# A change to a kernel

A Trainium2 kernel in raw Bass. Each change is traced through the code before it is run; then its result is given, and at the end why.

## The inputs

From the reference program:

~~~python
kernel_name = 'mk_cond_resid_d4_seqx_r4_e2dbf8'
~~~

The reference program's inputs, by name, type and shape:

~~~text
x: float32 [64, 64, 512]
itok_B_1_198: int32 [64]
itok_Bx257_0_4111: int32 [64, 257]
itok_B_37_3939: int32 [64]
itok_B_0_15: int32 [64]
itok_B_0_6: int32 [64]
L0_cond_weights: float32 [200, 64, 64]
L1_cond_Wq: float32 [512, 512]
L1_cond_Wk: float32 [256, 512]
L1_cond_Wv: float32 [256, 512]
L1_cond_Wo: float32 [512, 512]
L1_cond_q_norm_scale: float32 [64]
L1_cond_k_norm_scale: float32 [64]
L1_cond_k_blocks: float32 [4112, 4, 16, 64]
L1_cond_v_blocks: float32 [4112, 4, 16, 64]
L2_cond_W: float32 [16, 512, 512]
L2_cond_b: float32 [16, 512]
L3_cond_W: float32 [512, 512]
L3_cond_A: float32 [8, 16, 512]
L3_cond_Bm: float32 [8, 512, 16]
L3_cond_scalings: float32 [8]
~~~

## The kernel

This version passes the check below. Parts that the changes do not touch are left out, as marked.

~~~python
from contextlib import ExitStack
import concourse.bass as bass
from concourse import mybir
F32 = mybir.dt.float32
I32 = mybir.dt.int32
F32R = mybir.dt.float32r
BF16 = mybir.dt.bfloat16
ALU = mybir.AluOpType
ACT = mybir.ActivationFunctionType
AXX = mybir.AxisListType.X
NB, T, D = 64, 64, 512
PAIRS = NB // 2
P = 128
KC = D // P
H, G, HD = 8, 4, 64
GP = G // 2
BLOCK, NBLK, NPOOL = 16, 257, 4112
# ... lines 18 to 20 left out
SLOTS = 21
SPAN = SLOTS * BLOCK
CH = SPAN // 3
NCH = 3
WSLOTS = 5
NW = NB * WSLOTS
SLOT_MAX = NBLK - SLOTS
RUNS, WRUNS = NBLK - SLOTS + 1, NBLK - WSLOTS + 1
MSPLIT = 512 // (2 * BLOCK)
A_MAX = (NBLK * BLOCK - T) - BLOCK * SLOT_MAX
MASKW = SPAN + A_MAX
# ... lines 32 to 38 left out
SPLACE = NB * SLOTS // 3
SPER = SLOTS // 3
SHIFTW = CH + (SPER - 1) * BLOCK
# ... lines 42 to 45 left out
class Pair:
    def __init__(self, i, par):
        self.i, self.par, self.n = i, par, i * 2 + par
    def move(self, by):
        return Pair(self.i + (self.par + by) // 2, (self.par + by) % 2)
def at(tile, per_tile, i):
    return tile * per_tile + (i + 1)
def wait(eng, sem, value):
    if isinstance(value, int) and value <= 0:
        return
    eng.wait_ge(sem, value)
def wait_all(eng, passed, *pairs):
    for sem, value in pairs:
        wait(eng, sem, value)
    eng.sem_inc(passed, 1)
# ... lines 61 to 65 left out
def build(nc, t, out):
    ctx = ExitStack()
    with ctx:
        def sb(name, shape, dt=F32):
            return ctx.enter_context(nc.sbuf_tensor(name, shape, dt))
        def sem(name):
            return ctx.enter_context(nc.semaphore(name))
        bank = [ctx.enter_context(nc.psum_tensor(f"bank{i}", [P, 512], F32)) for i in range(8)]
        x1_d = nc.dram_tensor("x1_scratch", [PAIRS, P, D], F32).ap()
        qt_d = nc.dram_tensor("qt_scratch", [PAIRS, P, D], F32).ap()
        kv_d = nc.dram_tensor("kv_scratch", [NB * T, KVW], F32).ap()
        tab_d = nc.dram_tensor("tab_scratch", [NB, SLOTS], F32).ap()
        tabw_d = nc.dram_tensor("tabw_scratch", [NB, WSLOTS], F32).ap()
        x_v = t["x"].rearrange("(n p) f -> n p f", p=P)
        kvd_v = kv_d.rearrange("(n p) f -> n p f", p=P)
        out_v = out.rearrange("(n p) f -> n p f", p=P)
        w0_v = t["w0"].rearrange("(s c) d -> s c d", c=T)
        w2_v = t["w2"].rearrange("(e p) f -> e p f", p=P)
        b2_v = t["b2"].unsqueeze(1).to_broadcast([E, T, D])
        ident = sb("ident", [P, P])
        mask = sb("mask", [P, MASKW])
        pm = sb("pm", [P, 1], I32)
        pmf = sb("pmf", [P, 1])
        idxT = sb("idxT", [CH, 2 * NCH, NB], I32)
        moff = sb("moff", [1, NB], I32)
        eid = sb("eid", [1, NB], I32)
        adapt = sb("adapt", [P, NB])
# ... lines 93 to 98 stand in the diff
        def late(tile, which):
            a, n = {"wo": (0, D), "w3": (KC * D, D), "a": (2 * KC * D, P), "b": (2 * KC * D + KC * P, D)}[which]
            k = 1 if which == "b" else KC
            return tile[:, a:a + k * n].rearrange("p (k n) -> p k n", k=k)
        s_const = sem("const_ready")
        s_small = sem("small_in")
        s_tabg = sem("page_numbers_in")
        s_posin = sem("positions_in")
        s_pass_pool = sem("pool_passed")
        s_pass_dve = sem("dve_passed")
        s_prep = sem("prep_step")
        s_wqkv = [sem(f"wqkv_in{k}") for k in range(KC)]
        s_wlate = sem("late_weights_in")
        s_tabout = sem("tables_out")
        s_tabin = sem("tables_back")
        s_cnt = sem("counts_ready")
        s_lw = sem("writers_ready")
        s_placed = sem("writers_placed")
        s_idx = sem("indices_ready")
# ... lines 118 to 123 left out
        s_wlh = sem("late_high")
        s_wl = sem("late_split")
# ... lines 126 to 134 left out
        s_xt = sem("x1t_ready")
        s_qps = sem("q_done")
        s_kvps = sem("kv_done")
        s_qe = sem("q_copied")
        s_kve = sem("kv_copied")
        s_var = sem("variance_ready")
        s_sd = sem("deviation_ready")
        s_rope = sem("rope_step")
        s_qr = sem("rotated_ready")
        s_kr = sem("keys_rotated")
        s_krl = sem("last_keys_rotated")
        s_qtp = sem("q_turned")
        s_qt = sem("qt_ready")
        s_x1o = sem("x1_out")
        s_qto = sem("qt_out")
        s_kvo = sem("kv_out")
# ... lines 151 to 156 stand in the diff
                return pa.enter_context(nc.sbuf_tensor(name, shape, dt))
            wlr = sa("wlr", [P, NWL])
            wqkv = wlr[:, 0:KC * 1024].rearrange("p (k n) -> p k n", k=KC)
            wqh = sa("wqh", [P, KC, 1024], F32R)
            wql = sa("wql", [P, KC, 1024], F32R)
            bd = sa("bd", [P, P])
            X = sa("X", [P, D])
            X1 = sa("X1", [P, D])
            XTH = sa("XTH", [P, KC, P], F32R)
            XTL = sa("XTL", [P, KC, P], F32R)
            QK = sa("QK", [P, H + G, HD])
            SQ = sa("SQ", [P, H + G, HD])
            RT = sa("RT", [P, H + G, HD])
            SW = sa("SW", [P, H + G, HD])
            KVR = sa("KVR", [P, KVW])
            QR = sa("QR", [P, H, HD])
# ... lines 173 to 177 left out
            tab1 = sa("tab1", [P, 2, PAIRS, HD])
            tab2 = sa("tab2", [P, 2, PAIRS, HD])
# ... lines 180 to 182 left out
            kvb = sa("kvb", [P, PAIRS], I32)
            cond = sa("cond", [1, NB], I32)
            pos = sa("pos", [P, PAIRS])
            trig = sa("trig", [P, 5, PAIRS, HD // 2])
            ang, tr, trk = trig[:, 0], trig[:, 1:3], trig[:, 3:5]
            kvi = sa("kvi", [NB, 1], I32)
            kvf = sa("kvf", [NB, 1])
            ti = sa("ti", [NB, 1], I32)
            si = sa("si", [NB, 1], I32)
            slot0 = sa("slot0", [NB, 1])
            slotw = sa("slotw", [NB, 1])
            rw = sa("rw", [NB, 1])
            kri = sa("kri", [1, NB], I32)
            krf = sa("krf", [1, NB])
            kr2 = sa("kr2", [1, NB], I32)
            kr3 = sa("kr3", [1, NB])
            i257 = sa("i257", [NB, NW], I32)
            f257 = sa("f257", [NB, NW])
            i80i = sa("i80i", [NB, WSLOTS * BLOCK], I32)
            u80 = sa("u80", [NB, WSLOTS * BLOCK])
# ... lines 203 to 210 stand in the diff
            mxi = sa("mxi", [NB, WSLOTS], I32)
            mxf = sa("mxf", [NB, WSLOTS])
            row21 = sa("row21", [NB, 1], I32)
# ... lines 214 to 220 stand in the diff
            mr = [shared[:, i * NB * SLOTS:(i + 1) * NB * SLOTS] for i in range(WSLOTS - 1)] + [mr_last[:, :]]
            tab21 = sa("tab21", [NB, SLOTS])
            tab5 = sa("tab5", [NB, WSLOTS])
            flat = trig[0:NB, :, :, :].rearrange("p a b c -> p (a b c)")
            phys = flat[:, 0:SPAN].rearrange("p (m u) -> p m u", u=BLOCK)
            none, some = (trig[0:CH, 3 + i, :, :].rearrange("p b c -> p (b c)")[:, 0:NCH * NB] for i in range(2))
            ew, twb = wlr[0:NB, 0:NW], wlr[0:NB, NW:2 * NW]
            trb = wlr[0:NB, 2 * NW:2 * NW + NB * SLOTS].rearrange("p (b s) -> p b s", s=SLOTS)
            adi = sa("adi", [P, NB], I32)
            adf = sa("adf", [P, NB])
            pni = sa("pni", [P, 1], I32)
            pns = sa("pns", [P, 1], I32)
# ... lines 233 to 239 stand in the diff
                for cut in cuts:
                    if cut + 1 - begin <= 2:
                        for p in range(begin, cut + 1):
                            body(p)
                    else:
                        with eng.Fori(begin, cut + 1) as p:
                            body(p)
                    begin = cut + 1
                    if cut in between:
                        between[cut]()
            def has_pair(q):
                return not isinstance(q, int) or 0 <= q < PAIRS
            def in_turn(*parts):
                def run():
                    for part in parts:
# ... lines 255 to 257 left out
            def is_last(p):
                return isinstance(p, int) and p == PAIRS - 1
            PREP = {}
            @block.vector
            def _(dve):
# ... lines 263 to 297 left out
                rest = angles(EARLY, PAIRS)
# ... lines 299 to 307 left out
                def indices():
# ... lines 309 to 323 left out
                    step(v.scalar_tensor_tensor(rw[:, :], slotw[:, :], -float(BLOCK), kvf[:, :], ALU.mult, ALU.add))
                    yield
                    step(v.scalar_tensor_tensor(krf[:, :], kr3[:, :], float(BLOCK), krf[:, :], ALU.mult, ALU.subtract))
                    yield
                    step(v.tensor_scalar(moff[:, :], krf[:, :], float(A_MAX), None, ALU.add))
                    yield
                    step(v.tensor_copy(f257[:, :], i257[:, :]))
                    step(v.tensor_copy(shift[:, :], shiftf[:, :]))
# ... lines 332 to 344 left out
                    step(v.scalar_tensor_tensor(v80[:, :], u80[:, :], float(T), v80[:, :], ALU.is_lt, ALU.mult))
# ... lines 346 to 348 left out
                    step(v.tensor_copy(v80b[:, :], v80[:, :]))
                    yield
                    by_slot = v80[:, :].rearrange("p (a b) -> p a b", a=WSLOTS)
                    step(v.tensor_scalar(c80[:, :, 0, :], by_slot, pmf[0:NB, 0:1], None, ALU.mult))
                    yield
                    step(v.scalar_tensor_tensor(c80[:, :, 1, :], u80[:, :].rearrange("p (a b) -> p a b", a=WSLOTS),
# ... lines 355 to 361 left out
                    for i in range(WSLOTS):
# ... lines 363 to 367 left out
                    for i in range(WSLOTS):
# ... lines 369 to 373 left out
                    beaten = bank[5][0:NB, 0:WSLOTS * BLOCK].rearrange("p (a b) -> p a b", a=WSLOTS)
                    for part in range(2):
                        step(v.scalar_tensor_tensor(uc[:, :, part, 0:BLOCK], beaten, 0.0, c80[:, :, part, :],
                                                    ALU.is_equal, ALU.mult), "uc")
                    yield
                    io = f257[:, 0:BLOCK].unsqueeze(1).to_broadcast([NB, SLOTS, BLOCK])
                    step(v.scalar_tensor_tensor(phys[:, :, :], tab21[:, :].unsqueeze(2).to_broadcast([NB, SLOTS, BLOCK]),
                                                float(BLOCK), io, ALU.mult, ALU.add))
                    yield
                    for n_ in range(3):
                        dve.wait_ge(s_lw, n_ + 1)
                        step(v.tensor_copy(parts[:, n_ * SPLACE:(n_ + 1) * SPLACE], bank[5 + n_][0:NB, 0:SPLACE]), "parts")
                    yield
                    dve.wait_ge(s_placed, 1)
                    lw, old = (bank[k][0:CH, 0:NCH * NB] for k in (5, 6))
# ... lines 389 to 391 left out
                    step(v.scalar_tensor_tensor(idxT[:, NCH:2 * NCH, :].rearrange("p c b -> p (c b)"), lw, -1.0, none,
                                                ALU.add, ALU.add))
                    v.tensor_tensor(idxT[:, 0:NCH, :].rearrange("p c b -> p (c b)"), old, some, ALU.add
                                    ).then_inc(s_idx, 1)
# ... lines 396 to 404 left out
                def first(q):
                    dve.wait_ge(s_xin, at(q, 16, 15))
                    dve.wait_ge(s_l0, at(q, 1, 0))
                    wait(dve, s_x1o, 16 * q)
# ... lines 409 to 416 left out
                def rotated(p, a, b, q, which):
                    dst, tab = ((RT, tab1), (SW, tab2))[which - 1]
                    v.tensor_tensor(dst[:, a:b, :], QK[:, a:b, :],
                                    tab[:, q, bass.ds(p, 1), :].to_broadcast([P, b - a, HD]),
# ... lines 421 to 423 left out
                def keys_then_queries(p):
                    hh, done = HD // 2, R * p
                    dve.wait_ge(s_kve, p + 1)
                    dve.wait_ge(s_x1o, 16 * PAIRS)
                    dve.wait_ge(s_xtp, PAIRS)
# ... lines 429 to 462 left out
                def body(p):
# ... lines 464 to 471 left out
                    if has_pair(p + 1) and not (isinstance(p, int) and p == 0):
# ... lines 473 to 518 left out
                def late_low(i):
                    def run():
                        dve.wait_ge(s_wlh, i + 1)
                        part = slice(i * 1024, (i + 1) * 1024)
                        split(wlh[:, part], wll[:, part], wlr[:, part]).then_inc(s_wl, 1)
# ... lines 524 to 527 left out
                between.update({7: more_tables(EARLY, 12), 9: more_tables(12, 16), 12: more_tables(16, 20),
                                13: more_tables(20, 24), 14: more_tables(24, 28), 22: more_tables(28, PAIRS)})
# ... lines 530 to 536 left out
            @block.sync
            def _(sp):
                sp.dma_start(cond[:, :], t["cond"].rearrange("(o b) -> o b", o=1)).then_inc(s_cond, 16)
                sp.dma_start(X[:, :], x_v[0]).then_inc(s_xin, 16)
                def blocks(q):
                    numbers = [sp.value_load(cond[0:1, bass.ds(q * 2 + half, 1)], min_val=0, max_val=S0 - 1)
                               for half in range(2)]
                    wait(sp, s_l0, q)
                    for half, number in enumerate(numbers):
                        part = slice(half * T, (half + 1) * T)
                        sp.dma_start(bd[part, part], w0_v[bass.ds(number, 1)]).then_inc(s_bd, 16)
# ... lines 548 to 550 left out
                sp.dma_start(kvb[0:T, :], t["kv2"][0, :].partition_broadcast(T)).then_inc(s_posin, 16)
                sp.dma_start(kvb[T:P, :], t["kv2"][1, :].partition_broadcast(T)).then_inc(s_posin, 16)
# ... lines 553 to 566 left out
                sp.dma_start(x1_d[0], X1[:, :]).then_inc(s_x1o, 16)
                def store_qt(q):
                    sp.wait_ge(s_qt, at(q, 1, 0))
                    sp.dma_start(qt_d[bass.ds(q, 1)], QT[:, :, :, :].rearrange("p b c t -> p (b c t)")
                                 ).then_inc(s_qto, 16)
                def body(p):
                    if has_pair(p + 2):
                        blocks(p + 2)
                    if has_pair(p + 1):
                        sp.wait_ge(s_x1, at(p + 1, 1, 0))
                        sp.dma_start(x1_d[bass.ds(p + 1, 1)], X1[:, :]).then_inc(s_x1o, 16)
                    if has_pair(p + 2):
                        sp.dma_start(X[:, :], x_v[bass.ds(p + 2, 1)]).then_inc(s_xin, 16)
                    if has_pair(p - 2) and not is_last(p - 1):
                        store_qt(p - 2)
                    if has_pair(p - 1):
# ... lines 583 to 588 left out
                        sp.dma_start(kvd_v[bass.ds(p - 1, 1)], rows[:, :]).then_inc(s_kvo, 16)
                    if is_last(p - 1):
                        store_qt(p - 2)
                def tables_out():
                    sp.wait_ge(s_prep, PREP["tables"])
                    sp.dma_start(tab_d, tab21[:, :]).then_inc(s_tabout, 16)
                    sp.dma_start(tabw_d, tab5[:, :]).then_inc(s_tabout, 16)
                def tables_in():
                    sp.wait_ge(s_tabout, 32)
                    sp.dma_start(twb[:, :], tabw_d.rearrange("b s -> (b s)").partition_broadcast(NB)
                                 ).then_inc(s_tabin, 16)
                    sp.dma_start(trb[:, :, :].rearrange("p b s -> p (b s)"),
                                 tab_d.rearrange("b s -> (b s)").partition_broadcast(NB)).then_inc(s_tabin, 16)
                def late_weights(*loads):
                    def run():
                        sp.wait_ge(s_lw, 3)
# ... lines 605 to 612 stand in the diff
                    24: late_weights((late(wlr, "w3"), t["w3T"].rearrange("(k p) n -> p k n", p=P))),
                    25: late_weights((late(wlr, "a"), t["aT"].rearrange("(k p) n -> p k n", p=P)),
                                     (late(wlr, "b")[:, 0, :], t["bT"]))})
                store_qt(PAIRS - 1)
                sp.wait_ge(s_x1o, 16 * PAIRS)
                sp.wait_ge(s_kvo, 16 * PAIRS)
            @block.gpsimd
            def _(pool):
                made = [0]
                def make(ins):
                    made[0] += 1
                    ins.then_inc(s_const, 1)
                    pool.wait_ge(s_const, made[0])
                def counting(tile, step, base, up):
                    make(nc.gpsimd.iota(tile, pattern=[[step, tile.shape[1]]], base=base, channel_multiplier=up))
                counting(pm[0:T, :], 0, 0, 1)
                counting(pm[T:P, :], 0, 0, 1)
# ... lines 630 to 634 left out
                for tile, step, base, up in ((i257[:, :], 1, 0, 0),
                                             (i80i[:, :], 1, 0, 0), (bco[:, :], 0, 1, T), (mxi[:, :], 1, 0, WSLOTS),
                                             (pni[:, :], 0, 0, 1)):
                    counting(tile, step, base, up)
                make(nc.gpsimd.memset(mask[:, :], 0.0))
                make(nc.gpsimd.memset(uc[:, :, :, :], 0.0))
                make(nc.gpsimd.memset(shiftf[:, :], 0.0))
                for h, value in enumerate((float(T), 1.0)):
                    m = shiftf[2 * BLOCK * h:2 * BLOCK * (h + 1), :]
                    make(nc.gpsimd.affine_select(out=m, in_=m, compare_op=ALU.not_equal, fill=value,
                                                 base=(SPER - 1) * BLOCK, pattern=[[-1, SHIFTW]], channel_multiplier=1))
                for j in range(2):
                    m = mask[T * j:T * (j + 1), :]
                    make(nc.gpsimd.affine_select(out=m, in_=m, compare_op=ALU.is_ge, fill=NEG, base=A_MAX,
                                                 pattern=[[-1, MASKW]], channel_multiplier=1))
                    make(nc.gpsimd.affine_select(out=m, in_=m, compare_op=ALU.is_ge, fill=NEG,
                                                 base=WINDOW - 1 - A_MAX, pattern=[[1, MASKW]],
                                                 channel_multiplier=-1))
                assert made[0] == N_CONST
                def body(p):
# ... lines 655 to 664 left out
                    wait(pool, s_kvo, 16 * p)
# ... lines 666 to 671 left out
                def pages():
                    pool.wait_ge(s_prep, PREP["rows"])
                    for out_, table, rows, runs in ((tabi21, "tab21", row21, RUNS), (tabi5, "tab5", row5, WRUNS)):
                        pool.indirect_dma_start(
                            out=out_[:, :], out_offset=None, in_=t[table],
                            in_offset=bass.IndirectOffsetOnAxis(ap=rows[:, 0:1], axis=0),
                            bounds_check=NB * runs - 1, oob_is_err=False).then_inc(s_tabg, 16)
                def first_rows(b, c):
                    def run():
                        if c == 0:
                            pool.wait_ge(s_idx, 1)
# ... lines 683 to 685 left out
                        a = (b * NCH + c) * KVW
                        pool.indirect_dma_start(
                            out=KVE[:, a:a + KVW], out_offset=None, in_=t["pool"],
                            in_offset=bass.IndirectOffsetOnAxis(ap=idxs_e[:, b, c:c + 1], axis=0),
                            bounds_check=NPOOL * BLOCK - 1, oob_is_err=False).then_inc(s_old_e[b][c], 16)
                    return run
                early = {25: first_rows(0, 0), 26: in_turn(first_rows(0, 1), first_rows(0, 2))}
                early.update({27 + c: first_rows(1, c) for c in range(NCH)})
                bodies(pool, body, {9: pages} | early)
                pool.wait_ge(s_kvo, 16 * PAIRS)
                for c in range(NCH):
                    pool.wait_ge(s_old_e[0][c], 16)
                    pool.indirect_dma_start(
                        out=KVE[:, c * KVW:(c + 1) * KVW], out_offset=None, in_=kv_d,
                        in_offset=bass.IndirectOffsetOnAxis(ap=idxs_e[:, 0, NCH + c:NCH + c + 1], axis=0),
                        bounds_check=NB * T - 1, oob_is_err=False).then_inc(s_new_e[0], 16)
            @block.scalar
            def _(act):
# ... lines 704 to 727 left out
                def keys_then_queries(p):
# ... lines 729 to 733 left out
                    act.wait_ge(s_x1, PAIRS)
# ... lines 735 to 740 left out
                    act.wait_ge(s_qto, 16 * (p - 1))
                    act.wait_ge(s_qtp, p)
                    copy(QT[:, :, :, :].rearrange("p b c t -> p c b t"),
                         bank[4][:, :].rearrange("p (c b t) -> p c b t", c=KC, b=2)).then_inc(s_qt, 1)
                    act.wait_ge(s_var, p + 2)
                    nc.scalar.activation(sd[:, 0:H], var[:, 0:H], ACT.Sqrt).then_inc(s_sd, 1)
                def body(p):
# ... lines 748 to 759 left out
                    if has_pair(p - 1):
                        wait(act, s_qto, 16 * (p - 1))
                        act.wait_ge(s_qtp, at(p - 1, 1, 0))
                        copy(QT[:, :, :, :].rearrange("p b c t -> p c b t"),
                             bank[4][:, :].rearrange("p (c b t) -> p c b t", c=KC, b=2)).then_inc(s_qt, 1)
                    if has_pair(p):
                        act.wait_ge(s_var, at(p, 1, 0))
                        nc.scalar.activation(sd[:, :], var[:, :], ACT.Sqrt).then_inc(s_sd, 1)
                        wait(act, s_kvo, 16 * p)
                        copy(KVR[:, G * HD:KVW], bank[3][:, G * HD:KVW]).then_inc(s_ve, 1)
                bodies(act, body, {6: lambda: sines(2, EARLY, PAIRS)} |
                       {26: in_turn(late_high(0), late_high(1))} | {p: late_high(p - 25) for p in (27, 28, 29)})
            @block.tensor
            def _(pe):
                mm = nc.tensor.matmul
                def counts():
                    pe.wait_ge(s_prep, PREP["later"])
                    for i2 in range(WSLOTS):
                        for i in range(WSLOTS):
                            last = mm(bank[5][0:NB, i2 * BLOCK:(i2 + 1) * BLOCK],
                                      later[:, i, :].rearrange("p (b s) -> p b s", s=WSLOTS)[:, :, i2],
                                      v80b[:, i * BLOCK:(i + 1) * BLOCK], start=(i == 0), stop=(i == WSLOTS - 1))
                    last.then_inc(s_cnt, 1)
                def writers():
                    pe.wait_ge(s_prep, PREP["uc"])
                    for n in range(3):
                        for i in range(WSLOTS):
                            last = mm(bank[5 + n][0:NB, 0:SPLACE], uc[:, i, :, :].rearrange("p h u -> p (h u)"),
                                      mr[i][:, n * SPLACE:(n + 1) * SPLACE],
                                      start=(i == 0), stop=(i == WSLOTS - 1))
                        last.then_inc(s_lw, 1)
                def placed():
                    pe.wait_ge(s_prep, PREP["parts"])
                    by = parts[:, :].rearrange("p (b c j) -> p j c b", c=NCH, j=SPER)
                    out_ = bank[5][0:CH, 0:NCH * NB].rearrange("p (c b) -> p c b", c=NCH)
                    for j in range(SPER):
                        at_ = (SPER - 1 - j) * BLOCK
                        mm(out_, shift[:, at_:at_ + CH], by[:, j], start=(j == 0), stop=(j == SPER - 1))
                    flat_ = phys[:, :, :].rearrange("p a b -> p (a b)")
                    for c in range(NCH):
# ... lines 800 to 821 left out
                def body(p):
                    if has_pair(p):
# ... lines 824 to 827 left out
                        for k in range(KC):
                            if isinstance(p, int) and p == 0:
# ... lines 830 to 833 left out
                        if isinstance(p, int) and p in middle:
# ... lines 835 to 841 left out
                    if has_pair(p - 1):
                        pe.wait_ge(s_qr, at(p - 1, 1, 0))
                        wait(pe, s_qt, p - 1)
# ... lines 845 to 848 left out
                        last.then_inc(s_qtp, 1)
                def busy(n):
                    for _ in range(n):
                        mm(bank[6][:, 0:P], ident[:, :], ident[:, :], start=True, stop=True)
                pe.wait_ge(s_const, IDENT_MADE)
                busy(20)
                l0(0)
                busy(4)
                xt(0)
                busy(8)
                bodies(pe, body, {p: lambda: None for p in (18, 19, 20, 21, 22, 23)})
        pb = ExitStack()
        with pb:
            def sbt(name, shape, dt=F32):
                return pb.enter_context(nc.sbuf_tensor(name, shape, dt))
# ... lines 864 to 871 stand in the diff
            PT = [sbt(f"PT{i}", [CH, NCH, P]) for i in range(2)]
            OTH = sbt("OTH", [P, KC, 2, T], F32R)
            OTL = sbt("OTL", [P, KC, 2, T], F32R)
            mx = sbt("mx", [P, 8])
            nb = sbt("nb", [P, 8])
            rs = sbt("rs", [P, 8])
            rinv = sbt("rinv", [P, 8])
            W2 = [[sbt(f"W2{i}{b}", [P, KC * D]) for b in range(2)] for i in range(2)]
            XB1 = sbt("XB1", [P, D])
            XB2 = sbt("XB2", [P, D])
            XB3 = sbt("XB3", [P, D])
            BB = sbt("BB", [P, D])
            XBB = sbt("XBB", [P, D])
            XO = sbt("XO", [P, D])
            XT2 = sbt("XT2", [P, KC, 2, T])
            XTH3 = sbt("XTH3", [P, KC, P], F32R)
            XTL3 = sbt("XTL3", [P, KC, P], F32R)
            XAM = sbt("XAM", [P, 2, T])
# ... lines 890 to 899 stand in the diff
            s_ktp = sem("keys_turned")
            s_kt = sem("kt_ready")
            s_s = sem("scores_done")
            s_mx = sem("max_ready")
            s_m = sem("masked_ready")
            s_e = sem("probs_ready")
            s_ptp = sem("probs_turned")
            s_pt = sem("pt_ready")
            s_pv = sem("pv_done")
            s_rinv = sem("sums_inverted")
            s_pn = sem("probs_normalised")
            s_oth = sem("ot_high")
            s_ot = sem("ot_ready")
            s_o = sem("o_done")
            s_x2 = sem("x2_ready")
            s_x2p = sem("x2_turned")
            s_xt2 = sem("x2t_ready")
            s_bb = sem("bias_rows_in")
            s_xbb = sem("bias_added")
            s_l2 = sem("l2_done")
            s_x3 = sem("x3_ready")
            s_x3p = sem("x3_turned")
            s_xt3h = sem("x3t_high")
            s_xt3 = sem("x3t_ready")
            s_xa = sem("xa_done")
            s_xam = sem("xa_masked")
            s_xah = sem("xa_high")
# ... lines 927 to 933 stand in the diff
                with eng.Fori(2, PAIRS // 2 - 1) as i:
                    body(Pair(i, 0), True, True, True)
                    body(Pair(i, 1), True, True, True)
                for n in range(PAIRS - 2, PAIRS + 2):
                    body(Pair(n // 2, n % 2), n < PAIRS, n <= PAIRS, True)
            def last_dense(p):
                return isinstance(p, int) and p == PAIRS
            def last_pair(pr):
                return isinstance(pr.n, int) and pr.n == PAIRS - 1
            @block.gpsimd
            def _(pool):
                def places(pr, b):
                    k, n = 2 * pr.par + b, pr.n * 2 + b
                    wait_all(pool, s_pass_pool, (s_new[k], 16 * NCH * pr.i))
                    nc.gpsimd.tensor_copy(idxs[k][:, :], idxT[:, :, bass.ds(n, 1)].rearrange("p a o -> p (a o)")
                                          ).then_inc(s_reg[k], 1)
                def body(pr, attention, dense, adapted):
                    if not attention:
                        return
                    p = pr.n
                    def used(b):
                        return 8 * (p - 2) + 4 * (b + 1)
                    def held(b):
                        k = 2 * pr.par + b
                        wait_all(pool, s_pass_pool, (s_pv, used(b)), (s_reg[k], at(pr.i, 1, 0)))
                        for c in range(NCH):
                            pool.indirect_dma_start(
                                out=KV[k][:, c, :], out_offset=None, in_=t["pool"],
                                in_offset=bass.IndirectOffsetOnAxis(ap=idxs[k][:, c:c + 1], axis=0),
                                bounds_check=NPOOL * BLOCK - 1, oob_is_err=False).then_inc(s_old[k][c], 16)
                    def fresh(b):
                        k = 2 * pr.par + b
                        for c in range(NCH):
                            wait_all(pool, s_pass_pool, (s_old[k][c], at(pr.i, 16, 15)))
                            pool.indirect_dma_start(
                                out=KV[k][:, c, :], out_offset=None, in_=kv_d,
                                in_offset=bass.IndirectOffsetOnAxis(ap=idxs[k][:, NCH + c:NCH + c + 1], axis=0),
                                bounds_check=NB * T - 1, oob_is_err=False).then_inc(s_new[k], 16)
                    first = isinstance(p, int) and p == 0
                    if not first:
                        held(0)
                        places(pr, 1)
                        fresh(0)
                        held(1)
                    else:
                        fresh(1)
                    if not last_pair(pr):
                        places(pr.move(1), 0)
                    if not first:
                        fresh(1)
                bodies(pool, body)
            @block.sync
            def _(sp):
                def queries(pr):
                    wait(sp, s_s, 8 * (pr.n - 1))
                    sp.dma_start(QB[pr.par][:, :, :, :].rearrange("p b c t -> p (b c t)"),
                                 qt_d[bass.ds(pr.n, 1)]).then_inc(s_qin[pr.par], 16)
                def store(q):
                    sp.wait_ge(s_xo, at(q, 1, 0))
                    sp.dma_start(out_v[bass.ds(q, 1)], XO[:, :]).then_inc(s_ost, 16)
                def windows(pr):
                    for b in range(2):
                        k, n = 2 * pr.par + b, pr.n * 2 + b
# ... lines 997 to 1004 stand in the diff
                        ahead = pr.move(1 + b)
                        if not (isinstance(p, int) and ahead.n >= PAIRS):
                            for c in range(NCH):
                                wait(sp, s_old[2 * ahead.par + 1 - b][c], at(ahead.i, 16, 15))
                    def weights(b):
                        e = sp.value_load(eid[0:1, bass.ds(p * 2 + b, 1)], min_val=0, max_val=E - 1)
                        wait(sp, s_l2, p - 1)
                        landed(b)
                        sp.dma_start(W2[pr.par][b][:, :], w2_v[bass.ds(e, 1)]).then_inc(s_w2in[pr.par][b], 16)
                    def bias_rows():
                        numbers = [sp.value_load(eid[0:1, bass.ds(p * 2 + b, 1)], min_val=0, max_val=E - 1)
                                   for b in range(2)]
                        wait(sp, s_xbb, p)
                        for b, e in enumerate(numbers):
                            sp.dma_start(BB[b * T:(b + 1) * T, :], b2_v[bass.ds(e, 1)]).then_inc(s_bb, 16)
                    if isinstance(p, int) and p == 0:
                        sp.wait_ge(s_new[1], 16 * NCH)
                    if isinstance(p, int) and p == 0:
                        sp.wait_ge(s_qto, 16 * PAIRS)
# ... lines 1024 to 1029 stand in the diff
                        store(p - 2)
                    if not attention:
                        return
                    wait(sp, s_x2, p)
                    sp.dma_start(XB1[:, :], x1_d[bass.ds(p, 1)]).then_inc(s_x1in, 16)
                    bias_rows()
                    weights(1)
                bodies(sp, body)
                sp.wait_ge(s_ost, 16 * PAIRS)
            @block.scalar
            def _(act):
                def copy(dst, src):
                    return nc.scalar.activation(dst, src, ACT.Copy)
                def keys(pr, b, gp):
                    act.wait_ge(s_ktp, at(pr.n, 4, 2 * b + gp))
                    copy(KT[b][:, gp, :], bank[4][:, 0:SPAN]).then_inc(s_kt, 1)
                def exp(p, u):
                    act.wait_ge(s_m, at(p, 8, u))
                    wait(act, s_ptp, p * 8 + u - 1)
                    nc.scalar.activation(PR[u % 2][:, :], SM[u % 2][:, :], ACT.Exp, bias=nb[:, u:u + 1],
                                         scale=SCALE, accum_out=rs[:, u:u + 1]).then_inc(s_e, 1)
                def probs(p, u):
                    act.wait_ge(s_ptp, at(p, 8, u))
                    wait(act, s_pv, p * 8 + u - 1)
                    copy(PT[u % 2][:, :, :].rearrange("p c t -> p (c t)"),
                         bank[2 + u % 2][0:CH, 0:NCH * P]).then_inc(s_pt, 1)
                def heads(p, b):
                    act.wait_ge(s_pv, at(p, 8, 4 * b + 3))
                    wait(act, s_o, p)
                    copy(OTH[:, :, b, :], bank[5][:, 0:256].rearrange("p (c t) -> p c t", c=KC)).then_inc(s_oth, 1)
# ... lines 1060 to 1080 left out
                        act.wait_ge(s_x2p, at(q, 1, 0))
                        copy(XT2[:, :, :, :].rearrange("p k b t -> p (k b t)"), bank[7][:, :]).then_inc(s_xt2, 1)
                    if attention:
                        probs(p, 2)
                        probs(p, 3)
                        keys(pr, 1, 1)
                        exp(p, 4)
                        exp(p, 5)
                        heads(p, 0)
                        probs(p, 4)
                        probs(p, 5)
                        if not last_pair(pr):
                            keys(pr.move(1), 0, 0)
                        exp(p, 6)
                        exp(p, 7)
                keys(Pair(0, 0), 0, 0)
                bodies(act, body)
            @block.vector
            def _(dve):
                v = nc.vector
                def low(dst, exact, high):
                    return v.tensor_tensor(dst, exact, high.bitcast(F32), ALU.subtract)
                def masked(pr, u):
                    p, k = pr.n, 2 * pr.par + u // 4
                    wait_all(dve, s_pass_dve, (s_fm[k], at(pr.i, 16, 15)), (s_e, p * 8 + u - 1), (s_s, at(p, 8, u)))
                    v.tensor_tensor_reduce(out=SM[u % 2][:, :], in0=bank[u % 2][:, 0:SPAN], in1=FM[k][:, :],
                                           scale=1.0, scalar=-3e38, op0=ALU.add, op1=ALU.max,
                                           accum_out=mx[:, u:u + 1]).then_inc(s_mx, 1)
                    dve.wait_ge(s_mx, at(p, 8, u))
                    v.tensor_scalar(nb[:, u:u + 1], mx[:, u:u + 1], -SCALE, None, ALU.mult).then_inc(s_m, 1)
                def norm(p, j):
                    dve.wait_ge(s_e, at(p, 8, 2 * j + 1))
                    v.reciprocal(rinv[:, 2 * j:2 * j + 2], rs[:, 2 * j:2 * j + 2]).then_inc(s_rinv, 1)
                    dve.wait_ge(s_rinv, at(p, 4, j))
                    for g2 in range(2):
                        v.tensor_scalar(PR[g2][:, :], PR[g2][:, :], rinv[:, 2 * j + g2:2 * j + g2 + 1], None,
                                        ALU.mult).then_inc(s_pn, 1)
                def heads(p, b):
# ... lines 1119 to 1129 left out
                def body(pr, attention, dense, adapted):
# ... lines 1131 to 1142 left out
                    if adapted:
                        dve.wait_ge(s_xa, at(r, 1, 0))
                        v.tensor_tensor(XAM[:, :, :], bank[1 if last_dense(p) else 7][:, 0:P].rearrange("p (b t) -> p b t", b=2),
                                        adapt[:, bass.ds(r * 2, 2)].unsqueeze(2).to_broadcast([P, 2, T]),
# ... lines 1147 to 1168 left out
                    if dense:
                        dve.wait_ge(s_x2, at(q, 1, 0))
                        dve.wait_ge(s_bb, at(q, 32, 31))
                        wait(dve, s_x3, q)
                        v.tensor_tensor(XBB[:, :], XB2[:, :], BB[:, :], ALU.add).then_inc(s_xbb, 1)
                    if last_dense(p):
                        out_sum(r, 0)
                        dve.wait_ge(s_xo, r + 1)
                    if attention:
                        masked(pr, 6)
                        masked(pr, 7)
                    if dense:
                        dve.wait_ge(s_xbb, at(q, 1, 0))
                        x3(q)
                    if attention:
                        norm(p, 3)
                bodies(dve, body)
            @block.tensor
            def _(pe):
                mm = nc.tensor.matmul
                wo_h, wo_l, w3_h, w3_l = late(wlh, "wo"), late(wll, "wo"), late(wlh, "w3"), late(wll, "w3")
                a_h, a_l, b_h, b_l = late(wlh, "a"), late(wll, "a"), late(wlh, "b"), late(wll, "b")
                def turn_x(tile, s_done):
                    for k in range(KC):
                        last = nc.tensor.transpose(bank[7][:, k * P:(k + 1) * P], tile[:, k * P:(k + 1) * P],
                                                   ident[:, :])
                    last.then_inc(s_done, 1)
                def keys(pr, b, gp):
                    k = 2 * pr.par + b
                    wait(pe, s_kt, 4 * pr.n + 2 * b + gp)
                    if gp == 0:
                        pe.wait_ge(s_new[k], at(pr.i, 16 * NCH, 16 * NCH - 1))
                    for c in range(NCH):
                        last = nc.tensor.transpose(bank[4][:, c * CH:(c + 1) * CH],
                                                   KV[k][:, c, gp * P:(gp + 1) * P], ident[0:CH, 0:CH])
                    last.then_inc(s_ktp, 1)
                def scores(pr, j):
                    p, b, gp = pr.n, j // 2, j % 2
                    if j == 0:
                        pe.wait_ge(s_qin[pr.par], at(pr.i, 16, 15))
                    pe.wait_ge(s_kt, at(p, 4, j))
                    wait(pe, s_mx, p * 8 + 2 * j)
                    for g2 in range(2):
                        rows = slice(g2 * HD, (g2 + 1) * HD)
                        mm(bank[g2][:, 0:SPAN],
                           QB[pr.par][rows, b, 2 * gp:2 * gp + 2, :].rearrange("p c t -> p (c t)"),
                           KT[b][rows, gp, :], start=True, stop=True).then_inc(s_s, 1)
                def turn(p, u):
                    pe.wait_ge(s_pn, at(p, 8, u))
                    wait(pe, s_pt, p * 8 + u - 1)
                    for c in range(NCH):
# ... lines 1220 to 1222 left out
                def values(pr, j):
# ... lines 1224 to 1227 left out
                    for c in range(NCH):
                        for g2 in range(2):
                            g = 2 * gp + g2
                            last = mm(bank[5][g2 * HD:(g2 + 1) * HD, gp * P:(gp + 1) * P],
                                      KV[2 * pr.par + b][:, c, (G + g) * HD:(G + g + 1) * HD], PT[g2][:, c, :],
                                      start=(c == 0), stop=(c == NCH - 1))
                            if c == NCH - 1:
# ... lines 1235 to 1243 left out
                def expert(pr, a, b):
# ... lines 1245 to 1247 left out
                    for k in range(a, b):
                        for half in range(2):
                            if k == 0:
                                pe.wait_ge(s_w2in[pr.par][half], at(pr.i, 16, 15))
                            last = mm(bank[6][half * T:(half + 1) * T, :], XT2[:, k, half, :],
                                      W2[pr.par][half][:, k * D:(k + 1) * D], start=(k == 0), stop=(k == KC - 1),
# ... lines 1254 to 1354 left out
                keys(Pair(0, 0), 0, 0)
                bodies(pe, body)
def kernel(**inputs):
# ... lines 1358 to 1364 left out
    wq = a["L1_cond_Wq"].reshape(H, HD, D)[order].reshape(H * HD, D)
    wo = a["L1_cond_Wo"].reshape(D, H, HD)[:, order].reshape(D, H * HD)
    def rows(pool):
        return pool.transpose(0, 2, 1, 3).reshape(NPOOL * BLOCK, G * HD)
    half = HD // 2
    arrays = {
        "x": a["x"].reshape(NB * T, D),
        "w0": a["L0_cond_weights"].reshape(S0 * T, T),
        "cond": cond,
        "kv2": kv.reshape(PAIRS, 2).T,
        "kv": kv,
        "tab21": np.lib.stride_tricks.sliding_window_view(tab, SLOTS, axis=1).reshape(NB * RUNS, SLOTS),
        "tab5": np.lib.stride_tricks.sliding_window_view(tab, WSLOTS, axis=1).reshape(NB * WRUNS, WSLOTS),
# ... lines 1378 to 1383 left out
        "wqkv": np.concatenate([wq, a["L1_cond_Wk"], a["L1_cond_Wv"]]).T,
        "woT": wo.T,
        "pool": np.concatenate([rows(a["L1_cond_k_blocks"]), rows(a["L1_cond_v_blocks"])], axis=1),
        "w2": a["L2_cond_W"].reshape(E, KC, P, D).transpose(0, 2, 1, 3).reshape(E * P, KC * D),
        "b2": a["L2_cond_b"],
        "w3T": a["L3_cond_W"].T,
        "aT": a["L3_cond_A"].reshape(NA * RANK, D).T,
        "bT": a["L3_cond_Bm"].transpose(0, 2, 1).reshape(NA * RANK, D),
# ... lines 1392 to 1396 left out
    out = nc.dram_tensor("out_dram", (NB * T, D), F32, kind="ExternalOutput").ap()
    build(nc, t, out)
    r = run_bass_kernel_spmd(nc, [{f"in_{k}": v for k, v in arrays.items()}], core_ids=[0])
    return r.results[0]["out_dram"].reshape(NB, T, D)
~~~

## The check

Each version is built for the chip and then run in the instruction-level simulator with its race detector on. The run must end, and the outputs must be finite and agree with the reference within bounds. A version can fail by a data race, a semaphore race, a deadlock, NaN or inf, wrong values, a read of memory that it has not written, or a refusal by the build. The simulator fills memory that was never written with NaN and refuses most reads of bytes that still belong to an earlier tile. The race detector takes semaphore waits and drains, with what follows from them, as order. Queue order serves between TensorE's matmuls and transposes, except in the row-tile case below; on another engine it does not order a compute instruction's write after an earlier compute instruction's read, whatever the distance. It also counts as data races, when nothing orders them, two engines on one PSUM bank and 32-partition quadrant, reads included; two matmuls from different row tiles of one tiling mode into one bank and quadrant; and two Pool instructions in which different Q7 cores both read or both write the same 16 partitions, the cores being counted from each operand's start partition. A wait on an engine's compute instruction covers its earlier compute instructions. Most reads of SBUF or PSUM bytes last written under another tensor's name are refused, padding included.

## Change 1, to the kernel above

~~~diff
--- before.py
+++ after.py
@@ -93,6 +93,9 @@
         KVE = sb("KVE", [CH, 2 * NCH * KVW])
         idxs_e = sb("idxs_e", [CH, 2, 2 * NCH], I32)
         QT = sb("QT", [P, 2, KC, T])
+        early = sb("early", [P, D + 2 * SPAN])
+        QB0 = early[:, 0:D].rearrange("p (b c t) -> p b c t", b=2, c=KC)
+        FM_e = [early[:, D + i * SPAN:D + (i + 1) * SPAN] for i in range(2)]
         NWL = KC * D * 2 + KC * P + D
         wlh = sb("wlh", [P, NWL], F32R)
         wll = sb("wll", [P, NWL], F32R)
@@ -151,6 +154,8 @@
         s_reg_e = [sem(f"gather_args{i}") for i in range(2)]
         s_old_e = [[sem(f"kv_old{i}_{c}") for c in range(NCH)] for i in range(2)]
         s_new_e = [sem(f"kv_new{i}") for i in range(2)]
+        s_fm_e = [sem(f"window_mask_in{i}") for i in range(2)]
+        s_qin_e = sem("qt_in0")
         pa = ExitStack()
         with pa:
             def sa(name, shape, dt=F32):
@@ -203,8 +208,9 @@
             v80 = sa("v80", [NB, WSLOTS * BLOCK])
             c80 = sa("c80", [NB, WSLOTS, 2, BLOCK])
             uc = sa("uc", [NB, WSLOTS, 2, 2 * BLOCK], BF16)
-            parts = sa("parts", [NB, NB * SLOTS], BF16)
-            shiftf = sa("shiftf", [NB, SHIFTW])
+            parts = early[0:NB, 0:NB * SLOTS // 2].bitcast(BF16)
+            f_at = NB * SLOTS // 2 + WSLOTS * BLOCK // 2
+            shiftf = early[0:NB, f_at:f_at + SHIFTW]
             shift = sa("shift", [NB, SHIFTW], BF16)
             bco = sa("bco", [NB, 1], I32)
             bcf = sa("bcf", [NB, 1])
@@ -214,7 +220,7 @@
             row5 = sa("row5", [NB, 1], I32)
             tabi21 = sa("tabi21", [NB, SLOTS], I32)
             tabi5 = sa("tabi5", [NB, WSLOTS], I32)
-            v80b = sa("v80b", [NB, WSLOTS * BLOCK], BF16)
+            v80b = early[0:NB, NB * SLOTS // 2:NB * SLOTS // 2 + WSLOTS * BLOCK // 2].bitcast(BF16)
             later = sa("later", [NB, WSLOTS, NW], BF16)
             shared = KVE[0:NB, 0:(WSLOTS - 1) * NB * SLOTS // 2].bitcast(BF16)
             mr_last = sa("mr_last", [NB, NB * SLOTS], BF16)
@@ -233,7 +239,7 @@
             pnf = sa("pnf", [P, 1])
             scal = sa("scal", [P, 1])
             N_SMALL = 6
-            block = pa.enter_context(nc.Block())
+            block = ctx.enter_context(nc.Block())
             def bodies(eng, body, between={}):
                 cuts = sorted({1, PAIRS - 3, PAIRS - 2, PAIRS - 1, PAIRS} | set(between))
                 begin = 0
@@ -605,8 +611,16 @@
                         for dst, src in loads:
                             sp.dma_start(dst, src).then_inc(s_wlate, 16)
                     return run
+                def first_pair():
+                    sp.wait_ge(s_idx, 1)
+                    sp.wait_ge(s_qto, 16)
+                    sp.dma_start(QB0.rearrange("p b c t -> p (b c t)"), qt_d[0]).then_inc(s_qin_e, 16)
+                    for b in range(2):
+                        m0 = sp.value_load(moff[0:1, b:b + 1], min_val=0, max_val=A_MAX)
+                        sp.dma_start(FM_e[b], mask[:, bass.ds(m0, SPAN)]).then_inc(s_fm_e[b], 16)
                 sp.wait_ge(s_const, N_CONST)
                 bodies(sp, body, {
+                    28: first_pair,
                     12: tables_out,
                     13: tables_in,
                     23: late_weights((late(wlr, "wo"), t["woT"].rearrange("(k p) n -> p k n", p=P))),
@@ -864,8 +878,8 @@
             KV = [KVE[:, i * NCH * KVW:(i + 1) * NCH * KVW].rearrange("p (c f) -> p c f", c=NCH) for i in range(2)]
             KV += [sbt(f"KV{i}", [CH, NCH, KVW]) for i in range(2, 4)]
             idxs = [idxs_e[:, i, :] for i in range(2)] + [sbt(f"idxs{i}", [CH, 2 * NCH], I32) for i in range(2, 4)]
-            FM = [sbt(f"FM{i}", [P, SPAN]) for i in range(4)]
-            QB = [sbt(f"QB{i}", [P, 2, KC, T]) for i in range(2)]
+            FM = FM_e + [sbt(f"FM{i}", [P, SPAN]) for i in range(2, 4)]
+            QB = [QB0, sbt("QB1", [P, 2, KC, T])]
             KT = [sbt(f"KT{i}", [P, GP, SPAN]) for i in range(2)]
             SM = [sbt(f"SM{i}", [P, SPAN]) for i in range(2)]
             PR = [sbt(f"PR{i}", [P, SPAN]) for i in range(2)]
@@ -890,10 +904,10 @@
             XAH = sbt("XAH", [P, P], F32R)
             XAL = sbt("XAL", [P, P], F32R)
             s_reg = s_reg_e + [sem(f"gather_args{i}") for i in range(2, 4)]
-            s_fm = [sem(f"window_mask_in{i}") for i in range(4)]
+            s_fm = s_fm_e + [sem(f"window_mask_in{i}") for i in range(2, 4)]
             s_old = s_old_e + [[sem(f"kv_old{i}_{c}") for c in range(NCH)] for i in range(2, 4)]
             s_new = s_new_e + [sem(f"kv_new{i}") for i in range(2, 4)]
-            s_qin = [sem(f"qt_in{i}") for i in range(2)]
+            s_qin = [s_qin_e, sem("qt_in1")]
             s_x1in = sem("x1_in")
             s_w2in = [[sem(f"w2_in{i}{b}") for b in range(2)] for i in range(2)]
             s_ost = sem("out_stored")
@@ -927,7 +941,6 @@
             s_xal = sem("xa_split")
             s_l3 = sem("l3_done")
             s_xo = sem("out_ready")
-            block = pb.enter_context(nc.Block())
             def bodies(eng, body):
                 for n in range(4):
                     body(Pair(n // 2, n % 2), True, n >= 1, n >= 2)
@@ -997,8 +1010,6 @@
                         m0 = sp.value_load(moff[0:1, bass.ds(n, 1)], min_val=0, max_val=A_MAX)
                         wait(sp, s_mx, 8 * (pr.n - 2) + 4 * (b + 1))
                         sp.dma_start(FM[k][:, :], mask[:, bass.ds(m0, SPAN)]).then_inc(s_fm[k], 16)
-                queries(Pair(0, 0))
-                windows(Pair(0, 0))
                 def body(pr, attention, dense, adapted):
                     p = pr.n
                     def landed(b):
@@ -1024,6 +1035,8 @@
                     if attention and not last_pair(pr):
                         queries(pr.move(1))
                         windows(pr.move(1))
+                    if isinstance(p, int) and p == 0:
+                        sp.wait_ge(s_new[3], 16 * NCH)
                     if attention:
                         weights(0)
                     if adapted:
~~~

### Trace

Step 1. Hunks in order.
- Lines 93: `early` [P, D + 2*SPAN] in the outer stack, with views `QB0` and `FM_e`.
- Lines 151: `s_fm_e` and `s_qin_e` are created early.
- Lines 203 and 214: `parts`, `shiftf` and `v80b` become views of `early`.
- Lines 233 and 927: one `nc.Block()` in `ctx`; the second Block of `pb` is gone.
- Lines 605: `first_pair` after sync trip 28 loads QB0 and FM_e.
- Lines 864 and 890: `FM`, `QB`, `s_fm` and `s_qin` take the early members.
- Lines 997: the opening `queries(Pair(0, 0))` and `windows(Pair(0, 0))` go.
- Lines 1024: sync waits for `s_new[3]` before `weights(0)` at p == 0.

Step 2. Do the views overlap? NB*SLOTS//2 = 672, so `parts` has float columns 0..672. `v80b` has 5*16/2 = 40 columns, 672..712. SHIFTW = 112 + 6*16 = 208, so `shiftf` has 712..920. The tile is 512 + 672 = 1184 wide. The views are disjoint and inside, and the start offsets are whole floats. QB0 is 0..512, FM_e[0] 512..848, FM_e[1] 848..1184; each is filled on all 128 partitions by its DMA before it is read, under the name `early`. No bytes are read unwritten.

Step 3. Does `first_pair` overwrite index data still in use? It opens with `sp.wait_ge(s_idx, 1)`. That increment is on DVE's last index add, after `dve.wait_ge(s_placed, 1)`. PE reads `v80b` in `counts` and `parts` in `placed`, and both precede `s_placed`; DVE copies `shiftf` into `shift` earlier. The `s_idx` wait covers all of these, and also the write of `moff`. `mask` is covered by `sp.wait_ge(s_const, N_CONST)`.

Step 4. Is qt_d[0] landed at `s_qto` 16? Two stores sharing a semaphore could fill the count between them, a hazard the Trainium skill's DMA page describes. Here ACT runs `wait(act, s_qto, 16 * (p - 1))` before it rewrites QT, and sync stores only after `s_qt`, so store 1 cannot be issued before store 0 has landed. The wait is sound. Consumers see `s_qin[0]` = 16 and `s_fm[0]`, `s_fm[1]` = 16, as `at(0, 16, 15)` asks.

Step 5. Can the added `s_new[3]` wait hang? Pool at p=0 runs `fresh(1)` for k=1, then places k=2. At p=1, `held(0)` has used(0) = -4, skipped; `held(1)` has used(1) = 0, skipped; `places(Pair(1,0),0)` wants `s_new[0]` = 48, given by Pool's first-phase tail. `fresh(1)` then brings `s_new[3]` to 48. None of this needs sync's later work or PE's scores. No cycle.

Step 6. The removed Block is the large change: phase two's tiles reuse the space of `pa`, and nothing now stops an engine from entering phase two while others finish phase one. Each entry has to be covered by semaphores.

Sync: at p == 0 it waits for `s_new[1]` and `s_qto` 16*PAIRS before QB1, FM[2], FM[3], W2, XB1 or BB are written. `s_qto` = 512 needs ACT's last QT copy, which needs PE's last turn and DVE's last rotated queries. W2 over the old projection weights is thus after PE's last projection, and the KVR bytes are free at `s_kvo` = 512.

Step 7. Pool: it enters with `pool.wait_ge(s_kvo, 16 * PAIRS)` passed. By allocation order KV2 and KV3 (6144 bytes per partition each) and the small idxs tiles would lie in the first 12.4 KB, inside `wlr` (5120 floats, 20480 bytes). ACT's last `late_high` is after trip 29, before its V copy for pair 31, so the last kv store covers it. DVE's schedule of `late_low` is in lines left out, so that half is not settled here.

Step 8. ACT: its first write is KT[0], after `act.wait_ge(s_ktp, 1)`. That comes from PE, which waited for `s_new[0]`, and so for the same kv stores. ACT's own earlier reads of `wlr` are covered through that chain.

Step 9. PE: its first call is `keys(Pair(0, 0), 0, 0)`. `wait(pe, s_kt, 0)` is skipped. `pe.wait_ge(s_new[k], ...)` has k=0, value 48. Then three transposes write `bank[4][:, c * CH:(c + 1) * CH]`. Who last used bank 4 in phase one? PE turns q there and ACT copies `bank[4]` into QT.

Last trip, p=32: PE runs `wait(pe, s_qt, p - 1)`, which is 31, so only pair 30's copy is known finished. It turns pair 31 into bank 4 and raises `s_qtp` to 32. ACT then waits for `s_qtp` 32 and `s_qto` 496, reads all of bank 4 and raises `s_qt` to 32. PE's first phase ends with `bodies(pe, ...)`, with no wait for 32 after it.

Step 10. Does `s_new[0]` = 48 imply `s_qt` = 32? Pool issues those gathers after `s_kvo` 512 and `s_old_e[0][c]` 16. Sync issues kv store 31 in trip 32 before `store_qt(30)`, because `if is_last(p - 1): store_qt(p - 2)` stands after it. So neither `s_qt` 31 nor 32 is behind that store through sync. ACT's V copy for pair 31 is in trip 31, before its trip-32 copy of bank 4. The old gathers are issued around trips 25 to 29. No printed edge leads from ACT's last bank 4 read to PE's first new transpose. The end of the first Block was what ordered the two, and the diff puts no `s_qt` wait in its place.

The two accesses are TensorE writing and ScalarE reading the same bank and all four quadrants. The Trainium skill's PSUM page names that pair as a collision unless a semaphore guards the bank. Gather latency makes a real overlap unlikely, but the detector counts order and not time.

Step 11. Other banks: `scores` writes banks 0 and 1 after `pe.wait_ge(s_kt, 1)`. That ACT copy follows ACT's whole first phase, which in turn covers DVE's reads up to the last queries. Bank 4 is the one met before any wait on ACT.

Step 12. Weighing. Views, values and waits of the moved loads close; no hang appears. The forecast is a data race on PSUM bank 4 between ACT's copy of the last turned queries and PE's first key transposes. What could still save it is a wait for `s_qt` in the unprinted lines before the opening `keys` call, which the earlier version had no need of. The unseen `late_low` schedule is a second, weaker risk of the same kind.

Verdict before the run: it fails with a data race (chance of passing: 24 in 100).

### Result

The version failed with a data race.

~~~text
RaceCondition: Single-core race (core 0)
READ(wlr) without proper synchronization with prior op WRITE(idxs2) which is Pool instruction #165, but this READ is only synchronized with Pool instructions through #158.
Prior Instruction I-2627 :  PL TensorCopy out=[dt.int32@idxs2_set:[[6, 112], [1, 6]]] in=[dt.int32@idxT_set+2:[[384, 112], [64, 6]]]  update:S[gather_args2]++1
Current Instruction I-975 : DVE TensorTensor wait:S[late_high]>=4 out=[dt.float32r@wll_set+3072:[[5120, 128], [1, 1024]]] in=[dt.float32@wlr_set+3072:[[5120, 128], [1, 1024]], dt.float32@wlh_set+3072:[[5120, 128], [1, 1024]]] op=AluOpType.subtract  update:S[late_split]++1
~~~

## Trying a fix

Step 7 left this half open. DVE's late_low(3), waiting for late_high >= 4, reads wlr columns 3072 to 4095. Pool instruction #165, `places` for pair 1, writes idxs2; DVE is ordered only after Pool #158. KV2 and KV3 take 2 * 6144 = 12288 bytes, so idxs2 starts at float 3072 of the old wlr. Changing `block = pa.enter_context(nc.Block())` to `ctx.enter_context` took away the order. Step 10's bank 4 gap has the same origin. A repair needs all five `s_wl` increments and `s_qt` = 32 before phase two. Pool's tail, before the gathers into slot 0, serves best: `s_new[0]` carries the order to PE, then ACT and DVE, and `s_new[1]` carries it to sync, whose FM[2] and QB1 also lie in wlr.

~~~diff
--- before.py
+++ after.py
@@ -708,4 +708,6 @@
                 bodies(pool, body, {9: pages} | early)
                 pool.wait_ge(s_kvo, 16 * PAIRS)
+                pool.wait_ge(s_qt, PAIRS)
+                pool.wait_ge(s_wl, NWL // 1024)
                 for c in range(NCH):
                     pool.wait_ge(s_old_e[0][c], 16)
~~~

NWL is 5120, so the second wait is for 5, the number of late_high slices. `s_qt` 32 follows PE's last turn, which follows DVE's last queries. Neither count needs the gathers that now wait, so no cycle appears. PE's first transpose, idxs2 and sync's first loads all come after both. The risks are the unprinted lines: a late_low count below five would hang, and a last DVE or Pool access outside these counts would still race. Chance of passing: 77 in 100.

The patched version passed the check.

The pass confirms that the two Pool waits, placed before the slot 0 gathers into `KVE`, order the two stages in the simulator; it was not run on a chip. They cure the fault. The three gathers from `kv_d` no longer overlap the last query turn or any late split still open; the early loads and the single Block stay. That `s_wl` reaches five rests on left-out lines; the pass shows that it does, since Pool would otherwise hang, but not that it ends there. Neither wait was tested alone.

## Why change 1 failed

The overview page of the Trainium skill decides the case: engines run independently, and unsynchronised access to the same memory is a real hazard. Before the change, the boundary between the two Blocks kept DVE's last first-stage reads ahead of Pool's second-stage writes. Pool's own entry waits, on `s_kvo` and `s_old_e`, did not follow from the late split. A chip could thus compute low weight halves from index bits in place of weights; not run.

The trace in hindsight. The trace forecast a data race, and one came, but on another pair. Step 6 found the root, the lost Block boundary; step 12 then put PSUM bank 4 first and called the `late_low` schedule "a second, weaker risk", which is the one reported.

Step 7 had the overlay right and left `late_low` open; the result settles that `s_kvo` does not cover its read of part 3. Step 6 did not carry that doubt to sync, whose FM[2] and QB1 would lie in the same old `wlr` bytes. Step 3 also leaned on unprinted lines for where `s_placed` is raised.

The bank 4 race was not reported. The patched version closes it through `pool.wait_ge(s_qt, PAIRS)`, which PE inherits from `s_new[0]`; whether the failing version would be refused for it alone was not run.

To carry over. When a Block boundary between two stages that share SBUF or PSUM is removed, list for each engine's first writes every engine that last read or wrote those bytes, or in PSUM that bank and quadrant, and look for an order, direct or inherited, after each such access, not just after the stores.
